# A change to a kernel

A Trainium2 kernel in raw Bass. Each change is traced through the code before it is run; then its result is given, and at the end why.

## The inputs

From the reference program:

~~~python
kernel_name = 'mk_recurrent_d1_jaxref_r4_507147'
_drawn_inputs = setup_inputs
def setup_inputs(seed: int=0):
    np.random.seed(seed)
    _w = jnp.asarray
    def _L0_attn_setup():
        import jax, jax.numpy as jnp
        import numpy as np
        import math
        NUM_RFS = 256
        DIM = 256
        OUT_DIM = 256
        B, S = (4, 512)
        def _rfs(xw, ab, AB, gs):
            dot_products = jnp.einsum('...d,rd->...r', xw, ab[:, None] * gs)
            correction = (0.5 * jnp.sum(xw * xw, axis=-1))[..., None] * (ab * ab)
            return 1.0 / math.sqrt(NUM_RFS) * AB * jnp.exp(dot_products - correction)
        key = jax.random.key(seed)
        k1, k2, k3, k4 = jax.random.split(key, 4)
        x = jax.random.normal(k1, (B, S, DIM), dtype=jnp.float32) * 0.03
        input_weights = jax.random.normal(k2, (OUT_DIM, DIM), dtype=jnp.float32) * 0.03
        xis = jax.random.uniform(k3, (NUM_RFS,), dtype=jnp.float32) * 0.5
        proj_matrix = jax.random.normal(k4, (NUM_RFS, DIM), dtype=jnp.float32)
        return {'x': x, 'input_weights': input_weights, 'xis': xis, 'proj_matrix': proj_matrix}
    _L0_attn_in = _L0_attn_setup()
    def _L0_ffn_setup():
        import jax, jax.numpy as jnp
        import numpy as np
        D_IN, D_HID = (256, 1024)
        def _ternary(key, shape):
            return jax.random.randint(key, shape, -1, 2).astype(jnp.float32)
        def _tlin(x, w, s):
            return jnp.einsum('bsi,oi->bso', x, w) * s
        key = jax.random.key(seed)
        ks = jax.random.split(key, 12)
        inv = lambda fan: 1.0 / np.sqrt(fan).astype(np.float32)
        return {'x': jax.random.normal(ks[0], (4, 512, D_IN), dtype=jnp.float32), 'w1_w': _ternary(ks[1], (D_HID, D_IN)), 'w1_s': jax.random.uniform(ks[2], (D_HID,), dtype=jnp.float32) * inv(D_IN), 'w2_w': _ternary(ks[3], (D_HID, D_IN)), 'w2_s': jax.random.uniform(ks[4], (D_HID,), dtype=jnp.float32) * inv(D_IN), 'h1_w': _ternary(ks[5], (D_HID, D_HID)), 'h1_s': jax.random.uniform(ks[6], (D_HID,), dtype=jnp.float32) * inv(D_HID), 'h2_w': _ternary(ks[7], (D_HID, D_HID)), 'h2_s': jax.random.uniform(ks[8], (D_HID,), dtype=jnp.float32) * inv(D_HID), 'w3_w': _ternary(ks[9], (D_IN, D_HID)), 'w3_s': jax.random.uniform(ks[10], (D_IN,), dtype=jnp.float32) * inv(D_HID)}
    _L0_ffn_in = _L0_ffn_setup()
    _d = {'L0_attn_x': _L0_attn_in['x'], 'L0_attn_input_weights': _L0_attn_in['input_weights'], 'L0_attn_xis': _L0_attn_in['xis'], 'L0_attn_proj_matrix': _L0_attn_in['proj_matrix'], 'L0_ffn_w1_w': _L0_ffn_in['w1_w'], 'L0_ffn_w1_s': _L0_ffn_in['w1_s'], 'L0_ffn_w2_w': _L0_ffn_in['w2_w'], 'L0_ffn_w2_s': _L0_ffn_in['w2_s'], 'L0_ffn_h1_w': _L0_ffn_in['h1_w'], 'L0_ffn_h1_s': _L0_ffn_in['h1_s'], 'L0_ffn_h2_w': _L0_ffn_in['h2_w'], 'L0_ffn_h2_s': _L0_ffn_in['h2_s'], 'L0_ffn_w3_w': _L0_ffn_in['w3_w'], 'L0_ffn_w3_s': _L0_ffn_in['w3_s']}
    _x0 = _d['L0_attn_x']
    _d['L0_attn_x'] = jax.random.normal(jax.random.fold_in(jax.random.key(seed), 1), (8, 1024, 256), dtype=_x0.dtype)
    del _x0
    return _d
def setup_inputs(seed=0):
    import zlib
    import numpy as np
    out = dict(_drawn_inputs(seed))
    spreads = {}
    factors = {}
    for name, (base, spread) in spreads.items():
        noise = np.random.default_rng([zlib.crc32(name.encode()), seed]).standard_normal(out[name].shape)
        drawn = base * np.exp(spread * noise) if base else spread * noise
        out[name] = jnp.asarray(drawn.astype(out[name].dtype))
    for name, factor in factors.items():
        out[name] = (out[name] * factor).astype(out[name].dtype)
    return out
~~~

## The kernel

This version passes the check below. Parts that the changes do not touch are left out, as marked.

~~~python
from contextlib import ExitStack
import concourse.bass as bass
from concourse import mybir
P = 128
D = 256
H = 1024
R = 256
T = 512
NB = T // P
KD = D // P
KH = H // P
RSQRT_SEED = float(0x5F3759DF)
ALU = mybir.AluOpType
ACT = mybir.ActivationFunctionType
F32 = mybir.dt.float32
F32R = mybir.dt.float32r
I32 = mybir.dt.int32
FF, DOT, H1, H2, USES = "gated", "features", "hidden 1", "hidden 2", 26
FIRST = {FF: 0, H1: 8, DOT: 16, H2: 18}
LATER = {FF: 0, DOT: 8, H1: 10, H2: 18}
NSTAGE = 3
PAIRS = [(2, 3), (6, 7), (0, 1)]
BANK_DOT = (6, 7)
BANK_XT = (6, 7)
# ... lines 25 to 38 stand in the diff
    out += [("h1", k) for k in range(KH)] + [("h2", k) for k in range(KH)]
    out += [("w3", k) for k in range(0, KH, 4)]
    return out
def build(nc, x, win, proj, cols_in, w3s_in, wT, out):
    NT = x.shape[0] // T
    chunks = layer_chunks()
    n_of = {name: sum(c[0] == name for c in chunks) for name in ("w1", "w2", "h1", "h2", "w3")}
    cover = [n_of["w1"] + n_of["w2"], n_of["h1"], n_of["h2"] + n_of["w3"]]
    upto = [cover[0], cover[0] + cover[1], sum(cover)]
    with ExitStack() as ctx:
        def sb(name, shape, dt=F32):
            return ctx.enter_context(nc.sbuf_tensor(name, shape, dt))
        def sem(name):
            return ctx.enter_context(nc.semaphore(name))
        W = {
            "w1": sb("w1", [P, KD, H], F32R), "w2": sb("w2", [P, KD, H], F32R),
            "h1": sb("h1", [P, KH, H], F32R), "h2": sb("h2", [P, KH, H], F32R),
            "w3": sb("w3", [P, KH, D], F32R),
        }
        PT = sb("PT", [P, 2, KD, R], F32R)
        WS = sb("WS", [P, 2, KD, D], F32R)
        with nc.sbuf_tensor("land", [P, KH, 1024], F32) as land:
            pass
        bufB = sb("bufB", [P, KH, 2, T], F32R)
        A = [sb("bufA", [P, KH, 2, T], F32R), bufB]
        xT = sb("xT", [P, KD, 2, T], F32R)
        F = sb("F", [P, KD, 2, T], F32R)
        qrow = sb("qrow", [P, T])
        stage = sb("stage", [P, NSTAGE, T])
        xin = sb("xin", [P, NB, D])
        res = sb("res", [P, NB, D])
        yt = sb("yt", [P, 2, T])
        WF = sb("WF", [P, KD, D])
        qw = sb("qw", [P, D])
        piece = sb("piece", [P, 2, 256])
        lo = sb("lo", [P, 2, 256], F32R)
        QB = sb("QB", [P, NB, P])
        cols = sb("cols", [P, 34])
        w3s = sb("w3s", [P, D])
        ident = sb("ident", [P, P])
        ones = sb("ones", [P, 1])
        ck = sb("ck", [P, 32])
        ckr = sb("ckr", [P, 3])
        flags = sb("flags", [1, 3], I32)
        st = sb("st", [P, NB, 6])
        mv = sb("mv", [P, NB, 2])
        sm = sb("sm", [P, 4, NB])
        ss = sb("ss", [P, NB])
        ssw = sb("ssw", [P, KD])
        ab2 = sb("ab2", [P, KD])
        amp = sb("amp", [P, 3, KD])
        ps = ctx.enter_context(nc.psum_tensor("ps", [P, 8, T], F32))
        s_par = sem("s_par")
        s_pj = sem("s_pj")
        s_w3s = sem("s_w3s")
        s_wi = sem("s_wi")
        s_x = sem("s_x")
        s_res = sem("s_res")
        s_out = sem("s_out")
        g_cst = sem("g_cst")
        p_pw = sem("p_pw")
        p_qw = sem("p_qw")
        p_fl = sem("p_fl")
        p_dw = sem("p_dw")
        p_xT = sem("p_xT")
        p_q = sem("p_q")
        p_st = sem("p_st")
        p_y = sem("p_y")
        p_s = sem("p_s")
        a_ck = sem("a_ck")
        a_ab = sem("a_ab")
        a_pj = sem("a_pj")
# ... lines 111 to 116 stand in the diff
        v_ck = sem("v_ck")
        v_qw = sem("v_qw")
        v_pt = sem("v_pt")
        v_dw = sem("v_dw")
        v_wt = sem("v_wt")
        v_ckr = sem("v_ckr")
        v_fl = sem("v_fl")
        v_xn = sem("v_xn")
        v_qb = sem("v_qb")
        v_qr = sem("v_qr")
        v_xT = sem("v_xT")
        v_b = sem("v_b")
        v_e = sem("v_e")
        v_st = sem("v_st")
        v_y = sem("v_y")
        v_o = sem("v_o")
        lay = ("ff", "h1", "h2", "w3")
        g_raw = {n: [sem(f"g_raw_{n}{i}") for i in range(2)] for n in lay}
        g_lo = {n: sem("g_lo_" + n) for n in lay}
        p_us = {n: sem("p_us_" + n) for n in lay}
        def scale_col(layer, m):
            return cols[:, 8 * layer + m:8 * layer + m + 1]
        xis = cols[:, 32:34]
        def buf(t, layer):
            return A[(3 * t + layer) % 2]
        NS = KH + 2
        flat = [v[:, :, :].rearrange("p a b -> p (a b)") for v in (res, yt)]
        slots = [land[:, k, :] for k in range(KH)] + flat
        s_ck = [sem(f"s_ck{i}") for i in range(NS)]
        slot_of = [0, 1, 2, 3, 4, 5, 6, 7, 0, 1, 2, 3, 4, 5, 6, 7, 4, 5, 6, 7, 8, 9]
        assert len(slot_of) == len(chunks)
        def landed(i):
            return s_ck[slot_of[i]], 16 * slot_of[:i + 1].count(slot_of[i])
        def in_slot_before(i):
            return max((j for j in range(i) if slot_of[j] == slot_of[i]), default=None)
        pj = slots[8].rearrange("p (a b) -> p a b", a=4)[:, 0:2, :]
        wi = slots[9].rearrange("p (a b) -> p a b", a=4)[:, 0:2, :]
        QBw = slots[9][:, 2 * D:3 * D].rearrange("p (a b) -> p a b", a=2)
# ... lines 155 to 160 stand in the diff
            if name == "w3":
                return W[name][:, k:k + 4, :].rearrange("p a b -> p (a b)")
            return W[name][:, k, :]
        @block.sync
        def _(sp):
            sp.dma_start(xin[:, :, :], x_t[0]).then_inc(s_x, 16)
            sp.dma_start(cols[:, :], cols_in).then_inc(s_par, 16)
            sp.dma_start(pj[:, :, :], proj.rearrange("(a p) d -> p a d", p=P)).then_inc(s_pj, 16)
            sp.dma_start(wi[:, :, :], win.rearrange("(a p) d -> p a d", p=P)).then_inc(s_wi, 16)
            def load_x(t):
                sp.wait_ge(p_xT, t)
                sp.wait_ge(a_sq, NB * t)
                sp.dma_start(xin[:, :, :], x_t[t]).then_inc(s_x, 16)
            for i, (name, k) in enumerate(chunks):
                if slot_of[i] == 8:
                    sp.wait_ge(p_qw, 1)
                    sp.wait_ge(a_sqw, 2)
                if in_slot_before(i) is not None:
                    sp.wait_ge(v_ck, in_slot_before(i) + 1)
                n = 4 if name == "w3" else 1
                sp.dma_start(slots[slot_of[i]].rearrange("p (a b) -> p a b", a=n),
                             w_kpm[name][:, k:k + n, :]).then_inc(landed(i)[0], 16)
                if i + 1 == upto[0]:
                    sp.dma_start(w3s[:, :], w3s_in).then_inc(s_w3s, 16)
                if i + 1 == upto[1] and NT > 1:
                    load_x(1)
            sp.wait_ge(v_ck, len(chunks))
            def store(t):
                for j in range(2):
                    sp.wait_ge(v_o, 2 * t + j + 1)
                    sp.dma_start(o_t[t][:, 2 * j:2 * j + 2, :], res[:, 2 * j:2 * j + 2, :]).then_inc(s_out, 16)
            for t in range(NT):
                if t:
                    store(t - 1)
                    sp.wait_ge(s_out, 32 * t)
                sp.dma_start(res[:, :, :], x_t[t]).then_inc(s_res, 16)
                if t + 2 < NT:
                    load_x(t + 2)
            store(NT - 1)
            sp.wait_ge(s_out, 32 * NT)
        @block.gpsimd
        def _(pool):
            pool.memset(ident[:, :], 0.0).then_inc(g_cst, 1)
            pool.memset(ones[:, :], 1.0).then_inc(g_cst, 1)
            pool.wait_ge(g_cst, 2)
            pool.affine_select(out=ident[:, :], in_=ident[:, :], compare_op=ALU.not_equal, fill=1.0,
                               base=0, pattern=[[-1, P]], channel_multiplier=1).then_inc(g_cst, 1)
            def stream(name, t, pieces):
# ... lines 209 to 216 left out
                for c, (_, rounded) in enumerate(pieces):
# ... lines 218 to 224 left out
                    dst = lo[:, c % 2, :].rearrange("p (a b) -> p a b", a=a)
                    pool.tensor_tensor(dst, slot, rounded.bitcast(F32), ALU.subtract).then_inc(g_lo[name], 1)
            def pieces_of(name, m):
                blk = slice(m * P, (m + 1) * P)
                return [(w_kpm[name][:, k:k + 2, blk], W[name][:, k:k + 2, blk])
                        for k in range(0, w_kpm[name].shape[1], 2)]
            pieces = {n: [q for m in range(KH) for q in pieces_of(n, m)] for n in ("h1", "h2")}
            pieces["ff"] = [q for m in range(KH) for n in ("w1", "w2") for q in pieces_of(n, m)]
            pieces["w3"] = [(w_kpm["w3"][:, k:k + 1, :], W["w3"][:, k:k + 1, :])
                            for b in range(NB) for k in range(KH)]
            def load_flag(n):
                pool.wait_ge(v_fl, n + 1)
                return pool.value_load(flags[0:1, n:n + 1])
            rounds = {}
            for t in range(NT + 1):
                if t == 0:
                    rounds[0] = load_flag(0)
                if t < NT:
                    with pool.If(rounds[0] > 0):
                        if t:
                            pool.wait_ge(p_st, USES * t)
                        stream("ff", t, pieces["ff"])
                if t:
                    with pool.If(rounds[2] > 0):
                        pool.wait_ge(p_st, USES * t + (KH if t < NT else 0))
                        stream("w3", t - 1, pieces["w3"])
                if t == NT:
                    break
                if t == 0:
                    rounds[1] = load_flag(1)
                with pool.If(rounds[1] > 0):
                    pool.wait_ge(p_st, use(t, H1))
                    stream("h1", t, pieces["h1"])
                if t == 0:
                    rounds[2] = load_flag(2)
                with pool.If(rounds[2] > 0):
                    pool.wait_ge(p_st, use(t, H2))
                    stream("h2", t, pieces["h2"])
        @block.tensor
        def _(pe):
            def transposes(dst, src, blk):
                for b in range(src.shape[1]):
                    last = pe.transpose(dst[:, b * P:(b + 1) * P], src[:, b, blk * P:(blk + 1) * P], ident[:, :])
                return last
            def load_flag(n):
                pe.wait_ge(v_fl, n + 1)
# ... lines 271 to 277 stand in the diff
                                   for kd in range(KD) for wh in range(2) for xh in range(2)])
            def turn_x(t):
                pe.wait_ge(v_xn, t + 1)
                if t:
                    pe.wait_ge(v_e, KD * t)
                for kd in range(KD):
                    last = transposes(ps[:, BANK_XT[kd], :], xin, kd)
                last.then_inc(p_xT, 1)
            def turn_norms(t):
                pe.wait_ge(v_qb, t + 1)
# ... lines 288 to 323 stand in the diff
                        if t == 0 and m == 2:
# ... lines 325 to 337 stand in the diff
                            more.append((name, 4 * KH * t + 4 * m + kc,
                                         [(lo[:, kc % 2, q * P:(q + 1) * P], act[:, 2 * kc + q, h, :])
# ... lines 340 to 358 stand in the diff
                for b in range(NB):
                    if b == 0:
                        pe.wait_ge(v_st, use(t, DOT, KD))
                        if t == 0:
                            pe.wait_ge(v_wt, 2)
                        else:
                            pe.wait_ge(v_o, 2 * t)
                    if b == 2 and t + 1 < NT:
                        pe.wait_ge(v_qr, t + 2)
                    tok = slice(b * P, (b + 1) * P)
                    terms = [(F[:, r, h, tok], WS[:, g, r, :]) for r in range(KD) for h in range(2) for g in range(2)]
                    last = group(ps[:, BANK_S[b // 2], (b % 2) * D:(b % 2 + 1) * D], terms)
                    if b % 2:
                        last.then_inc(p_s, 1)
            def either(flag, layer):
                with pe.If(flag > 0):
# ... lines 375 to 404 stand in the diff
                if t == NT:
                    break
                if t:
# ... lines 408 to 416 stand in the diff
                    pe.wait_ge(a_st, use(t, H1, 7))
                    flag_sum(2)
                    for r in range(KD):
                        dot(ps[:, BANK_DW, r * D:(r + 1) * D], r, F, D).then_inc(p_dw, 1)
                    dots(t)
                if t + 1 < NT:
                    turn_x(t + 1)
                    turn_norms(t + 1)
                if t:
                    mix(t)
                if t == 0:
                    rounds[2] = load_flag(2)
                either(rounds[2], lambda general: hidden(t, 1, general))
                if t == 0:
                    mix(t)
        TAKE = {"start": [cover[0]], FF: [1] * KH, H1: [2, 2, 2, 1, 1, 1, 1, 0]}
        assert sum(TAKE[FF]) == cover[1] and sum(TAKE[H1]) == cover[2]
        @block.scalar
        def _(act):
            at = iter(range(len(chunks)))
            def take(n):
                for i in [next(at) for _ in range(n)]:
                    act.wait_ge(*landed(i))
                    act.activation(chunk_dst(i), slots[slot_of[i]], ACT.Identity).then_inc(a_ck, 1)
            def to_stage(i, bank, func, scale=1.0):
                act.wait_ge(p_st, i + 1)
                if i >= NSTAGE:
                    act.wait_ge(v_st, i - NSTAGE + 1)
                act.activation(stage[:, i % NSTAGE, :], ps[:, bank, :], func, scale=scale).then_inc(a_st, 1)
            def squares(dst, src, scratch, signal, before):
# ... lines 447 to 452 stand in the diff
                    act.wait_ge(v_qb, t)
                    act.wait_ge(v_o, 2 * (t - 1))
                    act.wait_ge(v_qr, t)
                for b in range(NB):
                    squares(ss[:, b:b + 1], xin[:, b, :], 0, a_sq, NB * t + b)
            def features(t):
                for r in range(KD):
                    act.wait_ge(v_e, KD * t + r + 1)
                    full = stage[:, use(t, DOT, r) % NSTAGE, :]
                    act.activation(full, full, ACT.Exp).then_inc(a_st, 1)
            def hidden(t, layer):
# ... lines 464 to 470 stand in the diff
            act.activation(amp[:, 0, :], xis, ACT.Exp).then_inc(a_ab, 1)
            act.wait_ge(s_pj, 16)
            for a in range(KD):
                act.activation(pj[:, a, :], pj[:, a, :], ACT.Copy, scale=xis[:, a:a + 1]).then_inc(a_pj, 1)
# ... lines 475 to 489 stand in the diff
                        act.activation(yt[:, j, :], yt[:, j, :], ACT.Silu).then_inc(a_y, 1)
                if t == NT:
                    break
                if t:
                    features(t)
                hidden(t, 0)
                if t == 0:
                    for r in range(KD):
                        act.wait_ge(v_dw, r + 1)
                        act.activation(WF[:, r, :], WF[:, r, :], ACT.Exp).then_inc(a_ew, 1)
                    features(t)
                hidden(t, 1)
        @block.vector
        def _(dve):
            chained = [0]
            def link(ins):
                chained[0] += 1
                ins.then_inc(v_c, 1)
                dve.wait_ge(v_c, chained[0])
            at = iter(range(len(chunks)))
            def take(n):
                for i in [next(at) for _ in range(n)]:
                    dve.wait_ge(a_ck, i + 1)
                    slot = slots[slot_of[i]]
                    dve.scalar_tensor_tensor(out=slot, in0=slot, scalar=1.0,
                                             in1=chunk_dst(i).bitcast(F32), op0=ALU.mult, op1=ALU.not_equal,
                                             accum_out=ck[:, i:i + 1]).then_inc(v_ck, 1)
                    if i + 1 in upto:
                        n = upto.index(i + 1)
                        dve.wait_ge(v_ck, i + 1)
                        dve.reduce_sum(ckr[:, n:n + 1], ck[:, upto[n] - cover[n]:upto[n]],
                                       mybir.AxisListType.X).then_inc(v_ckr, 1)
                        waiting.append(n)
            waiting = []
# ... lines 524 to 530 stand in the diff
            def norm_cols(dst, sums):
                for b in range(dst.shape[1]):
                    last = dve.tensor_scalar(dst[:, b, :], sums[:, b:b + 1].to_broadcast([P, P]), -0.5, None, ALU.mult)
                return last
            def exponent(out, prods, r, norm):
                return dve.scalar_tensor_tensor(out=out, in0=norm, scalar=ab2[:, r:r + 1], in1=prods,
                                                op0=ALU.mult, op1=ALU.add)
            def stats(t, b):
                if b == 0:
                    dve.wait_ge(s_x, 16 * (t + 1))
                link(dve.bn_stats(st[:, b, :], xin[:, b, :]))
                return dve.bn_aggr(mv[:, b, :], st[:, b, :])
            def rstd():
                var, y, u = sm[:, 0, :], sm[:, 1, :], sm[:, 2, :]
                link(dve.tensor_scalar(var, mv[:, :, 1], 1e-5, None, ALU.add))
                link(dve.tensor_scalar(y.bitcast(I32), var.bitcast(I32), 1, None, ALU.logical_shift_right))
                link(dve.tensor_scalar(y.bitcast(I32), y.bitcast(I32), -1.0, RSQRT_SEED, ALU.mult, ALU.add))
                for _ in range(3):
                    link(dve.scalar_tensor_tensor(out=u, in0=y, scalar=-0.5, in1=y, op0=ALU.mult, op1=ALU.mult))
                    link(dve.tensor_tensor(u, u, var, ALU.mult))
                    link(dve.scalar_tensor_tensor(out=y, in0=u, scalar=1.5, in1=y, op0=ALU.add, op1=ALU.mult))
            def normalise(t, b):
                return dve.tensor_scalar(xin[:, b, :], xin[:, b, :], mv[:, b, 0:1], sm[:, 1, b:b + 1],
                                         ALU.subtract, ALU.mult)
            def part(t, n):
                if n < 4:
                    last = stats(t, n)
                    if n == 3:
                        link(last)
                elif n == 4:
                    rstd()
                    for b in range(NB):
                        last = normalise(t, b)
                    last.then_inc(v_xn, 1)
                elif n == 6:
                    dve.wait_ge(a_sq, NB * (t + 1))
# ... lines 567 to 575 stand in the diff
                dve.tensor_copy(qrow[:, :], ps[:, BANK_Q, :]).then_inc(v_qr, 1)
            def final(t):
                dve.wait_ge(s_res, 16 * (t + 1))
                for j in range(2):
                    dve.wait_ge(a_y, 2 * t + j + 1)
                    dve.wait_ge(p_s, 2 * t + j + 1)
                    link(dve.tensor_tensor(yt[:, j, :], yt[:, j, :], ps[:, BANK_S[j], :], ALU.mult))
                    o = res[:, 2 * j:2 * j + 2, :].rearrange("p a b -> p (a b)")
                    dve.tensor_tensor(o, o, yt[:, j, :], ALU.add).then_inc(v_o, 1)
            def exponents(t):
                for r in range(KD):
                    i = use(t, DOT, r)
                    dve.wait_ge(p_st, i + 1)
                    dve.wait_ge(v_st, i - NSTAGE + 1)
                    exponent(stage[:, i % NSTAGE, :], ps[:, BANK_DOT[r], :], r, qrow[:, :]).then_inc(v_e, 1)
            def features(t):
                for r in range(KD):
                    i = use(t, DOT, r)
                    dve.wait_ge(a_st, i + 1)
# ... lines 595 to 610 stand in the diff
                    if t == 0 and layer == 0:
                        take(TAKE[H1][m])
                        dve.wait_ge(v_ck, cover[0] + cover[1] + sum(TAKE[H1][:m + 1]))
                    dve.wait_ge(a_st, i + 1)
                    h = buf(t, 1 + layer)
                    split(h[:, m, 0, :], h[:, m, 1, :], stage[:, i % NSTAGE, :]).then_inc(v_st, 1)
                    if layer == 0 and m < 7 and t + 1 < NT:
                        part(t + 1, m)
            for n in range(5):
                part(0, n)
# ... lines 621 to 632 stand in the diff
                        i = use(t, FF, m)
                        if t == 0:
                            take(TAKE[FF][m])
                        full = stage[:, i % NSTAGE, :]
                        dve.wait_ge(a_st, i + 1)
                        dve.scalar_tensor_tensor(out=full, in0=ps[:, PAIRS[m % 3][1], :], scalar=scale_col(1, m),
# ... lines 639 to 645 stand in the diff
                        dve.wait_ge(p_y, 2 * (t - 1) + j + 1)
                        for b in range(2):
                            half = slice(b * D, (b + 1) * D)
                            last = dve.tensor_tensor(yt[:, j, half], ps[:, BANK_Y[j], half], w3s[:, :], ALU.mult)
                        last.then_inc(v_y, 1)
                if t == NT:
                    final(t - 1)
                    break
                if t:
# ... lines 655 to 665 stand in the diff
                    dve.wait_ge(p_dw, 2)
                    for r in range(KD):
                        exponent(WF[:, r, :], ps[:, BANK_DW, r * D:(r + 1) * D], r, qw[:, :]).then_inc(v_dw, 1)
                    dve.wait_ge(a_ab, 1)
                    link(dve.tensor_scalar(amp[:, 1, :], amp[:, 0, :], 1.0 / 16.0, None, ALU.mult))
                    link(dve.tensor_tensor(amp[:, 2, :], amp[:, 1, :], amp[:, 1, :], ALU.mult))
                    exponents(t)
                    features(t)
                if t + 1 < NT:
                    norm_row(t + 1)
                    turned(t + 1)
                if t == 0:
                    for r in range(KD):
                        dve.wait_ge(a_ew, r + 1)
                        w = WF[:, r, :]
                        link(dve.tensor_scalar(w, w, amp[:, 2, r:r + 1], None, ALU.mult))
                        split(WS[:, 0, r, :], WS[:, 1, r, :], w).then_inc(v_wt, 1)
                hidden(t, 1)
def kernel(**inputs):
    import numpy as np
    import concourse.bacc as bacc
    from concourse.bass_utils import run_bass_kernel_spmd as run
    a = {k.removeprefix("L0_"): np.asarray(v) for k, v in inputs.items()}
    x = a["attn_x"]
    def by_partition(v):
        return v.reshape(-1, P).T
    arrays = {
        "in_x": x.reshape(-1, D),
        "in_win": a["attn_input_weights"],
        "in_proj": a["attn_proj_matrix"],
        "in_cols": np.concatenate([by_partition(a[n]) for n in
                                   ("ffn_w1_s", "ffn_w2_s", "ffn_h1_s", "ffn_h2_s", "attn_xis")], axis=1),
        "in_w3s": np.broadcast_to(a["ffn_w3_s"], (P, D)),
    }
    for n in ("w1", "w2", "h1", "h2", "w3"):
        arrays["in_" + n] = a[f"ffn_{n}_w"].T
# ... lines 702 to 706 left out
    build(nc, t["in_x"], t["in_win"], t["in_proj"], t["in_cols"], t["in_w3s"],
          {n: t["in_" + n] for n in ("w1", "w2", "h1", "h2", "w3")}, out)
    r = run(nc, [arrays], core_ids=[0])
    return r.results[0]["out_0"].reshape(x.shape)
~~~

## The check

Each version is built for the chip and then run in the instruction-level simulator with its race detector on. The run must end, and the outputs must be finite and agree with the reference within bounds. A version can fail by a data race, a semaphore race, a deadlock, NaN or inf, wrong values, a read of memory that it has not written, or a refusal by the build. The simulator fills memory that was never written with NaN and refuses most reads of bytes that still belong to an earlier tile.

## Change 1, to the kernel above

~~~diff
--- before.py
+++ after.py
@@ -25,14 +25,17 @@
 BANK_Y = (0, 1)
 BANK_S = (4, 5)
 BANK_Q = 5
-BANK_FLAG = 3
+BANK_FLAG = (1, 1, 3)
 BANK_PT = 4
 BANK_WT = 0
-BANK_QW = 7
+BANK_QW = 1
 BANK_DW = 0
+BANK_BESIDE = (4, 5)
 def use(t, what, m=0):
     return USES * t + (LATER if t else FIRST)[what] + m
-def hidden_bank(m):
+def hidden_bank(t, layer, m):
+    if t == 0 and layer == 0 and m < len(BANK_BESIDE):
+        return BANK_BESIDE[m]
     return (m + 2) % 4
 def layer_chunks():
     out = [("w1", k) for k in range(KD)] + [("w2", k) for k in range(KD)]
@@ -111,6 +114,7 @@
         a_sqw = sem("a_sqw")
         a_sq = sem("a_sq")
         a_ew = sem("a_ew")
+        a_hi = sem("a_hi")
         a_st = sem("a_st")
         a_y = sem("a_y")
         v_c = sem("v_c")
@@ -155,6 +159,8 @@
         w_kpm = {n: w.rearrange("(k p) m -> p k m", p=P) for n, w in wT.items()}
         x_t = x.rearrange("(t p b) d -> t p b d", p=P, b=NB)
         o_t = out.rearrange("(t p b) d -> t p b d", p=P, b=NB)
+        def in_halves(v):
+            return v.rearrange("p (a b) -> p a b", a=2)
         block = ctx.enter_context(nc.Block())
         def chunk_dst(i):
             name, k = chunks[i]
@@ -271,7 +277,7 @@
                 return pe.value_load(flags[0:1, n:n + 1])
             def flag_sum(n):
                 pe.wait_ge(v_ckr, n + 1)
-                pe.matmul(ps[0:1, BANK_FLAG, n:n + 1], ckr[:, n:n + 1], ones[:, :],
+                pe.matmul(ps[0:1, BANK_FLAG[n], n:n + 1], ckr[:, n:n + 1], ones[:, :],
                           start=True, stop=True).then_inc(p_fl, 1)
             def dot(dst, r, src, n):
                 return group(dst, [(PT[:, wh, kd, r * P:(r + 1) * P], src[:, kd, xh, 0:n])
@@ -288,36 +294,63 @@
                 if t:
                     pe.wait_ge(v_o, 2 * (t - 1))
                 transposes(ps[:, BANK_Q, :], QB, 0).then_inc(p_q, 1)
-            def group(dst, terms, more=()):
+            def begin(dst, terms):
+                for n, (stat, mov) in enumerate(terms):
+                    pe.matmul(dst, stat, mov, start=(n == 0), stop=False)
+            def group(dst, terms, more=(), begun=0):
                 for n, (stat, mov) in enumerate(terms[:-1]):
-                    pe.matmul(dst, stat, mov, start=(n == 0), stop=False)
+                    if n >= begun:
+                        pe.matmul(dst, stat, mov, start=(n == 0), stop=False)
                 for name, c, piece_terms in more:
                     pe.wait_ge(g_lo[name], c + 1)
                     for stat, mov in piece_terms:
                         mm = pe.matmul(dst, stat, mov, start=False, stop=False)
                     mm.then_inc(p_us[name], 1)
                 return pe.matmul(dst, *terms[-1], start=False, stop=True)
+            def gated_terms(name, m):
+                return [(W[name][:, k, m * P:(m + 1) * P], xT[:, k, xh, :]) for k in range(KD) for xh in range(2)]
+            def hidden_terms(name, act, m, ks=range(KH)):
+                return [(W[name][:, k, m * P:(m + 1) * P], act[:, k, h, :]) for k in ks for h in range(2)]
+            def beside(k):
+                if k == 0:
+                    pe.wait_ge(v_pt, 1)
+                    pe.wait_ge(v_qr, 1)
+                pe.wait_ge(a_ck, cover[0] + k + 1)
+                pe.wait_ge(v_st, k + 1)
+                for m, bank in enumerate(BANK_BESIDE):
+                    terms = hidden_terms("h1", buf(0, 0), m, [k])
+                    for n, (stat, mov) in enumerate(terms):
+                        if (k, n) != (KH - 1, 1):
+                            pe.matmul(ps[:, bank, :], stat, mov, start=(k == 0 and n == 0), stop=False)
             def gated(t, general):
                 for m in range(KH):
                     if m == 0 and t:
                         pe.wait_ge(a_st, use(t - 1, H2, 6))
                     elif m == 2 and t:
                         pe.wait_ge(a_st, USES * t)
+                    elif m == 2:
+                        pe.wait_ge(v_pt, 2)
+                        pe.wait_ge(v_qw, 2)
                     elif m >= 3:
                         pe.wait_ge(v_b, KH * t + m - 2)
-                    blk = slice(m * P, (m + 1) * P)
                     for n, name in enumerate(("w1", "w2")):
                         c = 2 * m + n
-                        terms = [(W[name][:, k, blk], xT[:, k, xh, :]) for k in range(KD) for xh in range(2)]
+                        terms = gated_terms(name, m)
                         more = [("ff", 2 * KH * t + c, [(lo[:, c % 2, k * P:(k + 1) * P], xT[:, k, xh, :])
                                                          for k in range(KD) for xh in range(2)])] if general else []
-                        last = group(ps[:, PAIRS[m % 3][n], :], terms, more)
+                        last = group(ps[:, PAIRS[m % 3][n], :], terms, more,
+                                     begun=len(terms) - 1 if t == 0 and m < AHEAD else 0)
                     last.then_inc(p_st, 1)
+                    if t == 0 and m >= LAG:
+                        beside(m - LAG)
             def hidden(t, layer, general):
                 name, what, before = (("h1", H1, FF), ("h2", H2, H1))[layer]
                 act = buf(t, layer)
                 for m in range(KH):
-                    if m >= 4:
+                    first = t == 0 and layer == 0
+                    if first and m < 6:
+                        pe.wait_ge(v_b, KH)
+                    elif m >= 4:
                         pe.wait_ge(a_st, use(t, what, m - 3))
                     elif layer == 1:
                         pe.wait_ge(a_st, use(t, H1, m + 5))
@@ -325,13 +358,9 @@
                             pe.wait_ge(v_dw, 2)
                     elif m == 0:
                         pe.wait_ge(v_b, KH * t + 7)
-                        if t == 0:
-                            pe.wait_ge(v_pt, 2)
-                            pe.wait_ge(v_qr, 1)
-                    elif m >= 2 and t:
+                    elif m >= 2:
                         pe.wait_ge(v_y, 2 * (t - 1) + m - 1)
-                    blk = slice(m * P, (m + 1) * P)
-                    terms = [(W[name][:, k, blk], act[:, k, h, :]) for k in range(KH) for h in range(2)]
+                    terms = hidden_terms(name, act, m)
                     more = []
                     if general:
                         for kc in range(KH // 2):
@@ -340,19 +369,27 @@
                                           for q in range(2) for h in range(2)]))
                     if m == 0:
                         pe.wait_ge(v_st, use(t, before, KH))
-                    group(ps[:, hidden_bank(m), :], terms, more).then_inc(p_st, 1)
+                    group(ps[:, hidden_bank(t, layer, m), :], terms, more,
+                          begun=len(terms) - 1 if first and m < len(BANK_BESIDE) else 0).then_inc(p_st, 1)
             def down(t, general):
                 act = buf(t, 2)
                 for b in range(NB):
+                    tok = slice(b * P, (b + 1) * P)
+                    dst = ps[:, BANK_Y[b // 2], (b % 2) * D:(b % 2 + 1) * D]
+                    terms = [(act[:, k, h, tok], W["w3"][:, k, :]) for k in range(KH) for h in range(2)]
+                    begun = 0
+                    if b == 0 and t + 1 == NT:
+                        begun = len(terms) - 2
+                        pe.wait_ge(a_st, USES * NT)
+                        pe.wait_ge(v_st, USES * NT - 1)
+                        begin(dst, terms[:begun])
                     if b == 0:
                         pe.wait_ge(v_st, USES * (t + 1))
                         if t + 1 < NT:
                             pe.wait_ge(v_b, KH * (t + 1) + 6)
-                    tok = slice(b * P, (b + 1) * P)
-                    terms = [(act[:, k, h, tok], W["w3"][:, k, :]) for k in range(KH) for h in range(2)]
                     more = [("w3", NB * KH * t + KH * b + k, [(act[:, k, h, tok], lo[:, k % 2, :]) for h in range(2)])
                             for k in range(KH)] if general else []
-                    last = group(ps[:, BANK_Y[b // 2], (b % 2) * D:(b % 2 + 1) * D], terms, more)
+                    last = group(dst, terms, more, begun)
                     if b % 2:
                         last.then_inc(p_y, 1)
             def mix(t):
@@ -375,30 +412,38 @@
                     layer(True)
                 with pe.Else():
                     layer(False)
-            pe.wait_ge(g_cst, 3)
             def turn_weights():
                 pe.wait_ge(a_pj, 2)
                 for kd in range(KD):
                     last = transposes(ps[:, BANK_PT, kd * R:(kd + 1) * R], pj, kd)
                 last.then_inc(p_pw, 1)
                 pe.wait_ge(s_wi, 16)
-                pe.wait_ge(v_b, KH)
                 for kd in range(KD):
                     last = transposes(ps[:, BANK_WT, kd * D:(kd + 1) * D], wi, kd)
                 last.then_inc(p_pw, 1)
+            def turn_weight_norms():
                 pe.wait_ge(v_qw, 1)
-                transposes(ps[:, BANK_QW, 0:D], QBw, 0).then_inc(p_qw, 1)
+                transposes(ps[:, BANK_QW, D:2 * D], QBw, 0).then_inc(p_qw, 1)
             def dots(t):
                 for r in range(KD):
                     dot(ps[:, BANK_DOT[r], :], r, xT, T).then_inc(p_st, 1)
+            AHEAD, LAG = 2, 4
+            pe.wait_ge(g_cst, 3)
             turn_x(0)
+            turn_weights()
             rounds = {}
             for t in range(NT + 1):
                 if t < NT:
                     pe.wait_ge(v_xT, 2 * (t + 1))
                     if t == 0:
+                        for m in range(AHEAD):
+                            for n, name in enumerate(("w1", "w2")):
+                                pe.wait_ge(a_ck, n_of["w1"] * (n + 1))
+                                begin(ps[:, PAIRS[m][n], :], gated_terms(name, m)[:-1])
                         flag_sum(0)
+                        turn_norms(0)
                         rounds[0] = load_flag(0)
+                        turn_weight_norms()
                     either(rounds[0], lambda general: gated(t, general))
                 if t:
                     either(rounds[2], lambda general: down(t - 1, general))
@@ -408,9 +453,11 @@
                     pe.wait_ge(v_b, KH * (t + 1))
                     dots(t)
                 else:
-                    turn_weights()
-                    turn_norms(0)
-                    flag_sum(1)
+                    pe.wait_ge(v_b, 6)
+                    for k in range(KH - LAG, KH):
+                        if k == KH - 2:
+                            flag_sum(1)
+                        beside(k)
                     rounds[1] = load_flag(1)
                 either(rounds[1], lambda general: hidden(t, 0, general))
                 if t == 0:
@@ -447,6 +494,8 @@
                 if before:
                     act.wait_ge(signal, before)
                 act.activation(ps[:, BANK_Q, scratch:scratch + D], src, ACT.Square, accum_out=dst).then_inc(signal, 1)
+            def high(dst, full):
+                act.activation(dst, full, ACT.Identity).then_inc(a_hi, 1)
             def norms(t):
                 act.wait_ge(v_xn, t + 1)
                 if t:
@@ -464,7 +513,7 @@
                 for m in range(KH):
                     if t == 0 and layer == 0:
                         take(TAKE[H1][m])
-                    to_stage(use(t, (H1, H2)[layer], m), hidden_bank(m), ACT.Gelu, scale_col(2 + layer, m))
+                    to_stage(use(t, (H1, H2)[layer], m), hidden_bank(t, layer, m), ACT.Gelu, scale_col(2 + layer, m))
                     if layer == 0 and m == 5 and t + 1 < NT:
                         norms(t + 1)
             act.wait_ge(s_par, 16)
@@ -475,15 +524,25 @@
             act.wait_ge(s_wi, 16)
             for a in range(KD):
                 squares(ssw[:, a:a + 1], wi[:, a, :], D, a_sqw, a)
-            take(2)
+            take(TAKE["start"][0])
+            act.wait_ge(p_xT, 1)
+            for kd in range(KD):
+                high(xT[:, kd, 0, :], ps[:, BANK_XT[kd], :])
             norms(0)
-            take(TAKE["start"][0] - 2)
+            act.wait_ge(p_pw, 1)
+            high(PT[:, 0, :, :], in_halves(ps[:, BANK_PT, :]))
+            act.wait_ge(p_pw, 2)
+            high(F[:, :, 0, 0:D], in_halves(ps[:, BANK_WT, :]))
             for t in range(NT + 1):
                 if t < NT:
                     for m in range(KH):
                         if t == 0:
                             take(TAKE[FF][m])
                         to_stage(use(t, FF, m), PAIRS[m % 3][0], ACT.Silu, scale_col(0, m))
+                        if t == 0:
+                            for k in ([m - 1] if m else []) + ([m] if m == KH - 1 else []):
+                                act.wait_ge(v_b, k + 1)
+                                high(buf(0, 0)[:, k, 0, :], stage[:, use(0, FF, k) % NSTAGE, :])
                 if t:
                     for j in range(2):
                         act.wait_ge(v_y, 2 * (t - 1) + j + 1)
@@ -524,7 +583,7 @@
             def give_flag():
                 n = waiting.pop()
                 dve.wait_ge(p_fl, n + 1)
-                dve.tensor_copy(flags[0:1, n:n + 1], ps[0:1, BANK_FLAG, n:n + 1]).then_inc(v_fl, 1)
+                dve.tensor_copy(flags[0:1, n:n + 1], ps[0:1, BANK_FLAG[n], n:n + 1]).then_inc(v_fl, 1)
             def split(hi, rest, full):
                 link(dve.tensor_copy(hi, full))
                 return dve.tensor_tensor(rest, full, hi.bitcast(F32), ALU.subtract)
@@ -567,9 +626,15 @@
                     if t:
                         dve.wait_ge(p_q, t)
                     norm_cols(QB, ss).then_inc(v_qb, 1)
+            def rest(n, hi, lo_part, full):
+                dve.wait_ge(a_hi, n + 1)
+                return dve.tensor_tensor(lo_part, full, hi.bitcast(F32), ALU.subtract)
             def turned(t):
                 dve.wait_ge(p_xT, t + 1)
                 for kd in range(KD):
+                    if t == 0:
+                        rest(kd, xT[:, kd, 0, :], xT[:, kd, 1, :], ps[:, BANK_XT[kd], :]).then_inc(v_xT, 1)
+                        continue
                     split(xT[:, kd, 0, :], xT[:, kd, 1, :], ps[:, BANK_XT[kd], :]).then_inc(v_xT, 1)
             def norm_row(t):
                 dve.wait_ge(p_q, t + 1)
@@ -595,16 +660,12 @@
                     split(F[:, r, 0, :], F[:, r, 1, :], stage[:, i % NSTAGE, :]).then_inc(v_st, 1)
             def turned_weights(n):
                 if n == 0:
-                    dve.wait_ge(p_pw, 1)
-                    split(PT[:, 0, :, :], PT[:, 1, :, :],
-                          ps[:, BANK_PT, :].rearrange("p (a b) -> p a b", a=KD)).then_inc(v_pt, 1)
+                    rest(2, PT[:, 0, :, :], PT[:, 1, :, :], in_halves(ps[:, BANK_PT, :])).then_inc(v_pt, 1)
                 elif n == 1:
-                    dve.wait_ge(p_pw, 2)
-                    split(F[:, :, 0, 0:D], F[:, :, 1, 0:D],
-                          ps[:, BANK_WT, :].rearrange("p (a b) -> p a b", a=KD)).then_inc(v_pt, 1)
+                    rest(3, F[:, :, 0, 0:D], F[:, :, 1, 0:D], in_halves(ps[:, BANK_WT, :])).then_inc(v_pt, 1)
                 elif n == 2:
                     dve.wait_ge(p_qw, 1)
-                    dve.tensor_copy(qw[:, :], ps[:, BANK_QW, 0:D]).then_inc(v_qw, 1)
+                    dve.tensor_copy(qw[:, :], ps[:, BANK_QW, D:2 * D]).then_inc(v_qw, 1)
             def hidden(t, layer):
                 for m in range(KH):
                     i = use(t, (H1, H2)[layer], m)
@@ -621,12 +682,15 @@
             take(2)
             turned(0)
             take(TAKE["start"][0] - 2)
+            dve.wait_ge(a_sqw, 2)
+            norm_cols(QBw, ssw).then_inc(v_qw, 1)
+            part(0, 6)
             give_flag()
-            part(0, 6)
             dve.wait_ge(s_par, 16)
             dve.tensor_tensor(ab2[:, :], xis, xis, ALU.mult)
-            dve.wait_ge(a_sqw, 2)
-            norm_cols(QBw, ssw).then_inc(v_qw, 1)
+            for n in range(3):
+                turned_weights(n)
+            norm_row(0)
             for t in range(NT + 1):
                 if t < NT:
                     for m in range(KH):
@@ -639,7 +703,13 @@
                                                  in1=full, op0=ALU.mult, op1=ALU.mult).then_inc(v_b, 1)
                         dve.wait_ge(v_b, KH * t + m + 1)
                         h = buf(t, 0)
-                        split(h[:, m, 0, :], h[:, m, 1, :], full).then_inc(v_st, 1)
+                        if t:
+                            split(h[:, m, 0, :], h[:, m, 1, :], full).then_inc(v_st, 1)
+                        for k in ([m - 1] if m else []) + ([m] if m == KH - 1 else []) if t == 0 else []:
+                            if k == KH - 1:
+                                give_flag()
+                            rest(4 + k, h[:, k, 0, :], h[:, k, 1, :],
+                                 stage[:, use(0, FF, k) % NSTAGE, :]).then_inc(v_st, 1)
                 if t:
                     dve.wait_ge(s_w3s, 16)
                     for j in range(2):
@@ -655,11 +725,6 @@
                     exponents(t)
                     final(t - 1)
                     features(t)
-                else:
-                    give_flag()
-                    for n in range(3):
-                        turned_weights(n)
-                    norm_row(0)
                 hidden(t, 0)
                 if t == 0:
                     give_flag()
~~~

### Trace

1. The diff, in order.
- Constants: flags 0 and 1 go to bank 1 and flag 2 to bank 3. `BANK_QW = 1`. New `BANK_BESIDE = (4, 5)`, and `hidden_bank(t, layer, m)`.
- New semaphore `a_hi`; view helper `in_halves`.
- `flag_sum` takes a bank per flag.
- PE: `begin`, `group(..., begun)`, `gated_terms`, `hidden_terms`, `beside`; new waits in `gated` and `hidden`.
- `down`: early start for the last tile, bank 0.
- PE prologue: `turn_weights` moves before the loop and loses `v_b >= KH`; QBw goes to bank 1, columns 256:512.
- `else` at t=0: `beside(4..7)` with `flag_sum(1)` at k=6.
- ACT: `high` writes high parts of xT, PT, F and bufA. `take(4)` is joined.
- DVE: `rest` replaces `split` at t=0 in `turned`, `turned_weights` and the gated loop; flag 1, norm and weight steps move earlier.

2. Do the `a_hi` counts match? ACT increments for xT twice, PT once, F once: 4. Then `high(buf(0, 0)[:, k, 0, :], ...)` gives 5+k. DVE waits `a_hi, n + 1` with n = 0, 1, 2, 3, 4+k, so 1, 2, 3, 4, 5+k. For k=7 both sides have 12. Only ACT increments it.

3. Prologue circular wait? ACT needs only DMA for chunks 0..3, then `p_xT 1`, then `v_xn 1` in `norms(0)`. DVE gives `v_xn` in parts 0..4 before `take(2)`. PE `turn_x(0)` follows `v_xn`, and `turn_weights` needs `a_pj 2` and `s_wi 16`, both early on ACT and SP. DVE then finishes chunk checks (`v_ckr 1`), `v_qw 1`, `v_qb 1` and `give_flag` on `p_fl 1`. PE reaches `flag_sum(0)` after `v_xT 2` and `a_ck 4`, with no later DVE step needed. PE then does `turn_norms(0)`, `load_flag(0)` and `turn_weight_norms`. DVE's `turned_weights` needs `a_hi 3`, `a_hi 4` and `p_qw 1`, and `norm_row` needs `p_q 1`; all come. No cycle.

4. Banks in the prologue. xT: banks 6 and 7 are read by ACT, then by DVE after `a_hi kd+1`; `begin` for m=1 writes 6 and 7 after `v_xT 2`, whose DVE increments follow both readers. PT in bank 4: ACT after `p_pw 1`, DVE after `a_hi 3`. WT in bank 0: ACT after `p_pw 2`, DVE after `a_hi 4`. ACT's square scratch in bank 5 ends before `v_qb 1`, since DVE first waits `a_sqw 2` and `a_sq 4`; only then does PE transpose QB there. Bank 1: DVE reads flag 0 before `v_fl 1`, and PE writes QBw's transpose only after `load_flag(0)`. The Trainium skill's PSUM page makes two engines in one bank and quadrant an error, reads included; none of these pairs meets.

5. Do early groups keep their written bits? That page says a first matmul clears bits over its whole 2 KiB bank. `begin` opens banks 2, 3, 6, 7; afterwards the flag goes to 1, QB to 5, QBw to 1. None is open. In `gated`, len(terms)=4, three are issued early, `begun=3` skips n=0..2, and the last uses `start=False, stop=True`. Sums are complete.

6. Gated loop at t=0. m=2 writes banks 0 and 1 after `v_pt 2` and `v_qw 2`. The second follows the flag 0 and qw reads on DVE. m=3 waits `v_b 1`, which frees banks 2 and 3; m=7 waits `v_b 5`, which frees 6 and 7. DVE's product at m waits `a_st m+1`, so ACT's read is done as well.

7. Does the delayed split lose a stage slot? At m=3 ACT writes slot 0 after `v_st 1`. That is `rest` for k=0, issued at DVE m=1, which waited for ACT's high read. At m=7 ACT overwrites slot 1 (k=4) after `v_st 5`. H1's first use, i=8, writes slot 2 after `v_st 6`; i=10 writes slot 1 after `v_st 8`. High reads at k wait `v_b k+1`. No slot is lost.

8. Progress through that loop: ACT at m stages m, then waits `v_b m` and writes high m-1. DVE at m makes product m, then waits `a_hi 4+m` for m-1. At m=7 the list is [6, 7]: ACT needs `v_b 8`, and DVE made that product after `a_st 8`. The conditional in DVE's `for` binds after `+`, so for t>0 the list is empty. Each k increments `v_st` once, 8 in all.

9. `beside`. k=0 runs after gated m=4 and waits `v_pt 1` (bank 4 free) and `v_qr 1` (bank 5 free). Each k waits `a_ck 4+k+1`, which is chunk h1 k, and `v_st k+1`, both halves of bufA. k=0..3 run in either branch of the flag; 4..7 follow. Terms: 8×2 minus (7,1) makes 15; `begun = len(terms) - 1` is 15, so the same sixteenth term closes the group. `AHEAD, LAG` are bound before any call of `gated`.

10. `flag_sum(1)` against DVE's `give_flag`: could they block each other? PE needs `v_st 6` (DVE m=6), then `v_ckr 2` from DVE's take at m=7. DVE emits `rest` for k=6, then waits `p_fl 2`. PE's `beside(6)` comes after the flag matmul, so it blocks nothing. The product at m=7 needs `p_st 8`, already issued before, and `beside(3)` needs only `v_st 4`. Bank 1 was last read by product m=5; `pe.wait_ge(v_b, 6)` closes that. `waiting` holds [1] then.

11. `hidden(0, 0)`: banks are 4, 5, 0, 1, 2, 3, 0, 1. m=2..5 write after `v_b 8`, all gated reads done; flag 1's read precedes `load_flag(1)`. m=6 waits `a_st 11`, which is m=2's Gelu; m=7 waits 12. Layer 1 starts at bank 2 with `a_st 13`, m=4's Gelu; m=1 takes bank 3 after 14 and after `load_flag(2)`. `flag_sum(2)` in bank 3 follows `a_st 15`. DW in bank 0 also follows it, m=6 being done.

12. Banks 4 and 5 afterwards: ACT's `norms(1)` writes bank 5 at m=5. That `to_stage` (i=13) waited `v_st 11`, so m=1's Gelu in bank 5 is over. `mix(0)` waits `v_st 18` for bank 4 and `v_qr 2` for bank 5.

13. The removed waits: `turn_weights` lost `v_b >= KH`, which guarded bank 0 after gated; it now runs before gated touches bank 0. `v_pt 2`/`v_qr 1` left hidden m=0 but sit at gated m=2 and `beside(0)`. `elif m >= 2` is reached only with t>0, since t=0 layer 0 is caught by `first`.

14. SP's chunk 20 overwrites pj after `p_qw 1` and `a_sqw 2`, and chunk 21 overwrites wi and QBw later. PE's transposes of pj and wi precede the QBw transpose, and the Trainium skill's TensorE page says matmuls complete in program order. Closed.

15. `down(15)`: `begun` is 14, k=0..6. `v_st 415` is use(15,H2,6)+1=415, so k=6 is split; `a_st 416` means bank 0's Gelu reads are over. After `v_st 416` terms 14 and 15 finish it. b=1 resets `begun` to 0 and starts only after b=0's group has ended.

16. Operands: ACT reads PSUM or SBUF and writes float32r SBUF, as the chunk copies do. `rest` has at most one PSUM input. PT's and F's destinations are [128, 2, 256], as `in_halves` gives. On DVE, `qw` and `qrow` are read only after `hidden(0, 0)`, whose `link` waits stand between.

17. No fault was found. The riskiest new access is the partial hidden sum in bank 5, shared with norms and scratch. `pe.wait_ge(v_qr, 1)` closes it beforehand and the stage waits close it afterwards. The elided parts of the kernel carry small residual risk. The forecast is a pass.

Verdict before the run: it passes the check (chance of passing: 90 in 100).

### Result

The version passed the check.

## Why change 1 passed

A near version failed with a data race:

~~~text
PsumBankConflict: PSUM bank conflict (core 0): DVE READ(ps) and the earlier PE WRITE(ps) both use PSUM bank 1, partitions 0-31, and nothing orders them: the earlier instruction is PE instruction #31 and engine DVE is only synchronized with PE instructions through #29.
Prior Instruction I-9557 :  PE Matmult out=[dt.float32@ps_set+896:[[4096, 128], [1, 128]]] in=[dt.float32@ident_set:[[128, 128], [1, 128]], dt.float32@yt_set+640:[[1024, 128], [1, 128]]] start_tensor_calc=True stop_tensor_calc=True is_transpose=True tile_size=(128, 128) tile_position=(0, 0)  update:S[p_qw]++1
[cut]
~~~

From that version to this one:

~~~diff
--- before.py
+++ after.py
@@ -442,7 +442,7 @@
                                 begin(ps[:, PAIRS[m][n], :], gated_terms(name, m)[:-1])
                         flag_sum(0)
-                        turn_weight_norms()
                         turn_norms(0)
                         rounds[0] = load_flag(0)
+                        turn_weight_norms()
                     either(rounds[0], lambda general: gated(t, general))
                 if t:
~~~

Bank 1 is where the near version broke. The change puts flag 0 there (`BANK_FLAG = (1, 1, 3)`) and also the transposes of `QBw` (`BANK_QW = 1`, columns 256 to 511).

In `give_flag`, DVE waits only for `p_fl` and then copies the flag out of bank 1. `v_qw` 1 is given before that copy, so PE's `v_qw` wait does not hold the transposes back. The copy increments `v_fl`, and `load_flag(0)` makes PE wait for `v_fl` 1. With `turn_weight_norms()` after `load_flag(0)`, the read is over before PE writes the bank again.

The near version issues `turn_weight_norms()` directly after `flag_sum(0)`. Its message names a PE transpose that updates `p_qw` and writes at `ps_set+896`. That is 512 + 256 + 128, the second block of the `QBw` transposes in bank 1. DVE is synchronized with PE only through #29, and this write is #31. The DVE instruction is not printed, but the counts single out the flag 0 copy. PE issues 16 transposes, then 12 early matmuls, so the flag matmul is its 29th and the `QBw` transposes are its 30th and 31st. A DVE read of bank 1 that has waited only through #29 has waited for `p_fl` alone, while the later `qw` copy waits for `p_qw`.

The columns differ, but the rule goes by bank. The message states it for bank 1, partitions 0-31, and the Trainium skill's PSUM page states it for bank and quadrant, reads included. On a chip such an overlap is a hardware error with possibly wrong data.

The trace in hindsight. The forecast was right. Step 4 decided it: "PE writes QBw's transpose only after `load_flag(0)`" is exactly the order that the near version lacks.

One step has a false phrase. Step 10 says "`beside(3)` needs only `v_st 4`". It also waits for `a_ck` 4 + 3 + 1 = 8. ACT meets that at its `take` for m=3, so the conclusion stands.

The recount otherwise agrees: `a_hi` 12, `begun` 15 and 14, `v_st` 415, and hidden banks 4, 5, 0, 1, 2, 3, 0, 1. Step 17 leaves the elided parts as a residual risk. The pass settles that for the simulator on the path its inputs take, and nothing about a chip.

To carry over. When a change moves two small PSUM results into one bank, check that the second TensorE write waits for the other engine's read of the first, even where their columns differ. A semaphore that the reader gives before its read does not order them.
